# A change to a kernel

A Trainium2 kernel in Tile. Each change is traced through the code before it is run; then its result is given, and at the end why.

## The inputs

The reference program's inputs, by name, type and shape:

~~~text
x: float32 [4096, 256]
adj: float32 [4096, 4096]
L0_gnn_W: float32 [256, 256]
L0_gnn_a: float32 [128, 4]
L0_gnn_bias: float32 [1, 256]
L0_gnn_res_w: float32 [256, 256]
L0_gnn_res_b: float32 [256]
L1_gnn_W1: float32 [64, 256]
L1_gnn_W2: float32 [64, 64]
L1_gnn_W3: float32 [64, 256]
L1_gnn_U1: float32 [2, 256, 256]
L1_gnn_U2: float32 [2, 256, 256]
L1_gnn_ln_g: float32 [256]
L1_gnn_ln_b: float32 [256]
~~~

## The kernel

This version passes the check below. Parts that the changes do not touch are left out, as marked.

~~~python
from contextlib import ExitStack
import concourse.bass as bass
import concourse.tile as tile
from concourse import mybir
from concourse.masks import make_identity
from concourse._compat import with_exitstack
F32 = mybir.dt.float32
I32 = mybir.dt.int32
I16 = mybir.dt.int16
U8 = mybir.dt.uint8
BF16 = mybir.dt.bfloat16
FP8 = mybir.dt.float8e4
AF = mybir.ActivationFunctionType
ALU = mybir.AluOpType
AX = mybir.AxisListType
PSUM = bass.MemoryType.PSUM
DRAM = bass.MemoryType.DRAM
P = 128
D = 256
H = 4
F = 64
DA = 64
STEPS = 2
NEG_SLOPE = -0.2
# ... lines 25 to 31 left out
def rsqrt_of(nc, pool, var, eps, name):
    std = pool.tile(list(var.shape), F32, tag="std", name=f"std{name}")
    nc.scalar.activation(std, var, AF.Sqrt, bias=eps)
# ... lines 35 to 39 left out
def rsqrt_by_exp(nc, eng, pool, var, eps, name):
    def tiny(tag):
        return pool.tile(list(var.shape), F32, tag=tag, name=f"{tag}{name}")
    lv = tiny("lv")
    nc.scalar.activation(lv, var, AF.Ln, bias=eps)
    r = tiny("r0")
    nc.scalar.activation(r, lv, AF.Exp, scale=-0.5)
    v = tiny("v")
    eng.tensor_scalar(v, var, EPS, -0.5, ALU.add, ALU.mult)
    def rest():
        u = tiny("u")
        eng.tensor_tensor(u, r, r, ALU.mult)
        eng.tensor_tensor(u, u, v, ALU.mult)
        r1 = tiny("r1")
        eng.scalar_tensor_tensor(r1, u, 1.5, r, ALU.add, ALU.mult)
        return r1
    return rest
@with_exitstack
def tile_graph_layers(
    ctx: ExitStack,
    tc: tile.TileContext,
    x: bass.AP,
# ... lines 62 to 68 stand in the diff
    W1T: bass.AP,
    W2T: bass.AP,
    W3T: bass.AP,
    U1T: bass.AP,
    U2T: bass.AP,
    ln_g: bass.AP,
    ln_b: bass.AP,
    out: bass.AP,
):
    nc = tc.nc
    N = x.shape[0]
    NT = N // P
    assert N <= 4096 and N % 1024 == 0
    nc.scalar.preload_act_table_set("natural_log_exp_and_others")
    const = ctx.enter_context(tc.tile_pool(name="const", bufs=1))
    dram = ctx.enter_context(tc.tile_pool(name="dram", bufs=1, space=DRAM))
    ident = const.tile([P, P], F32, name="ident")
    make_identity(nc, ident)
    eps = const.tile([P, 1], F32, name="eps")
    nc.gpsimd.memset(eps, EPS)
    xf = const.tile([P, NT, D + 1], F32, name="xf")
    w1 = const.tile([P, 2, DA], F32, name="w1")
    w2 = const.tile([DA, 2, DA], F32, name="w2")
    w3 = const.tile([P, 2, 2, DA], F32, name="w3")
    kT = const.tile([P, N // 2], F32, name="kT")
    def load_weights():
        nc.sync.dma_start(w1, W1T.rearrange("(c p) a -> p c a", p=P))
        for k in range(2):
            nc.sync.dma_start(w2[:, k, :], W2T)
            nc.sync.dma_start(w3[:, :, k, :], W3T.rearrange("(c p) a -> p c a", p=P))
    x1_d = dram.tile([N, D], F32, name="x1_d")
    xf1_d = dram.tile([N, D], F32, name="xf1_d")
    xa2_d = dram.tile([N, D], F32, name="xa2_d")
    src_d = dram.tile([2, H, N], F32, name="src_d")
# ... lines 103 to 113 stand in the diff
        tc, adjT, adj_d, parts_d, w1, w2, w3, kT, U1T, U2T, ln_g, ln_b, ident, eps, xf, x1_d,
        xf1_d, xa2_d, narrow, flag, out,
    )
# ... lines 117 to 124 stand in the diff
        )
WITH_FLAT = (1, 4, 7, 10, 13)
# ... lines 127 to 134 stand in the diff
    NT = N // P
    NB = N // 512
    HN = N // 2
# ... lines 138 to 172 stand in the diff
    nc.sync.dma_start(both[0:1, :], bias)
    nc.sync.dma_start(both[1:2, :], res_b)
    wT = two.tile([P, 2, D], F32, tag="2k", name="wT", bufs=4)
    for m in range(2):
        tp = ps.tile([P, 512], F32, tag="m", name=f"wT{m}")
        for c in range(2):
            nc.tensor.transpose(
                tp[:, c * P : (c + 1) * P], w[:, c, m * P : (m + 1) * P], ident
            )
        nc.vector.tensor_copy(wT[:, m, :], tp[:, :D])
    for c in range(2):
# ... lines 184 to 190 stand in the diff
        cols = slice(c * P, (c + 1) * P)
        nc.vector.tensor_tensor(rw[:, c, cols], rw[:, c, cols], ident, ALU.add)
    v = one.tile([P, NT, H, F], F32, name="v")
# ... lines 194 to 256 stand in the diff
        def sum(self, part):
            if part == 0:
                self.fp = ps.tile([P, 512], F32, tag="m", name="flat")
            hs = slice(0, H) if part == 2 else slice(2 * part, 2 * part + 2)
            at = slice(H, 2 * H) if part == 2 else hs
            for j in self.js:
                nc.tensor.matmul(
                    self.fp[:, at],
                    ones if part == 2 else v[:, j, hs, :].rearrange("p h f -> p (h f)"),
                    factors[:, 1, j, hs],
                    start=j == self.js[0],
                    stop=j == self.js[-1],
                )
        def evict(self):
            nc.scalar.copy(flat_sums[:, 1, :], self.fp[:, H : 2 * H])
            for k in range(2):
# ... lines 273 to 287 stand in the diff
            st = two.tile([P, 6], F32, tag="st", name=f"st{t0}_{q}")
            nc.vector.bn_stats(st, xf[:, t0 + q, :D])
            nc.vector.bn_aggr(mv[:, q, :], st)
        rstd = rsqrt_by_exp(nc, nc.vector, two, mv[:, :, 1], eps, f"g{t0}")
        def rest():
            r = rstd()
            less = two.tile([P, 4], F32, tag="less", name=f"less{t0}")
            nc.vector.scalar_tensor_tensor(less, mv[:, :, 0], -1.0, r, ALU.mult, ALU.mult)
            for q in range(4):
                y = xf[:, t0 + q, :D]
                nc.scalar.activation(
                    y, y, AF.Identity, scale=r[:, q : q + 1], bias=less[:, q : q + 1]
                )
            rows = slice(t0 * P, (t0 + 4) * P)
            nc.sync.dma_start(
                x1_d[rows, :].rearrange("(q p) d -> p q d", p=P), xf[:, t0 : t0 + 4, :D]
            )
        return rest
    def keys(b):
        xt = []
        for c in range(2):
            tp = ps.tile([P, 512], F32, tag="m", name=f"tpk{b}_{c}")
            for q in range(4):
                nc.tensor.transpose(
                    tp[:, q * P : (q + 1) * P], xf[:, b * 4 + q, c * P : (c + 1) * P], ident
                )
            t = two.tile([P, 512], F32, tag="2k", name=f"xk{b}_{c}", bufs=4)
            nc.scalar.copy(t, tp)
            xt.append(t)
        kp = ps.tile([P, 512], F32, tag="m", name=f"kp{b}")
        for c in range(2):
            nc.tensor.matmul(
                kp, w3[:, c].rearrange("p k a -> p (k a)"), xt[c], start=c == 0, stop=c == 1
            )
        half, at = divmod(b, NB // 2)
        rows = slice(half * DA, (half + 1) * DA)
        nc.scalar.copy(kT[rows, at * 512 : (at + 1) * 512], kp[rows, :])
    class Head:
        def __init__(self, half, h):
            self.half, self.h, self.id = half, h, f"{half}_{h}"
            self.cols = slice(half * HN, (half + 1) * HN)
            self.t0 = half * HT
            self.oT, self.op, self.rest = {}, {}, {}
        def load(self):
            def row(tag, k):
                t = two.tile([P, HN], F32, tag=tag, name=f"{tag}{self.id}")
                nc.sync.dma_start(
                    t, src_d[k, self.h : self.h + 1, self.cols].to_broadcast([P, HN])
                )
                return t
            self.src = row("src", 0)
            if by_factors:
                self.away = row("away", 1)
        def evict(self, k):
            t = two.tile([P, 512], F32, tag="2k", name=f"oT{self.id}_{k}", bufs=4)
            if by_factors:
                flat = flat_sums[:, k // 2, self.h : self.h + 1]
                nc.scalar.activation(t, self.acc[k], AF.Identity, bias=flat)
            else:
                nc.scalar.copy(t, self.acc[k])
            self.oT[k] = t
        def transpose(self, k):
            op = ps.tile([P, 512], F32, tag="m", name=f"op{self.id}_{k}")
            oT = self.oT.pop(k)
            self.op[k] = op.rearrange("p (q f) -> p q f", q=4)
            for q in range(4):
                nc.tensor.transpose(self.op[k][:, q, :], oT[:, q * P : (q + 1) * P], ident)
        def invert(self):
            sums = self.op.pop(2).rearrange("p q (b r) -> p q b r", b=HB)
# ... lines 357 to 369 stand in the diff
            self.rest.pop(b)()
        def keys(self, b):
            keys(self.half * HB + b)
    class Piece:
        def __init__(self, head, j):
            self.head, self.j, self.id = head, j, f"{head.id}_{j}"
            self.rows = slice(j * P, (j + 1) * P)
            self.less = by_factors and j % 16 not in WITH_FLAT
        def load(self):
            head = self.head
# ... lines 380 to 407 stand in the diff
        def edges_less(self):
            if self.less:
                self.e = two.tile([P, HN], F32, tag="e", name=f"e{self.id}", bufs=E_BUFS)
                nc.scalar.activation(
                    self.e, self.head.src, AF.Relu, scale=self.factor(0), bias=self.factor(2)
                )
        def others_less(self):
            if self.less:
                self.other = two.tile([P, HN], F32, tag="adj", name=f"other{self.id}", bufs=3)
                nc.scalar.activation(
                    self.other, self.head.away, AF.Identity, bias=self.factor(2)
                )
            else:
                self.other = self.head.away
        def edges(self):
            if not self.less:
                self.e = two.tile([P, HN], F32, tag="e", name=f"e{self.id}", bufs=E_BUFS)
                nc.vector.tensor_scalar(
                    self.e, self.head.src, self.factor(0), self.factor(1), ALU.mult, ALU.max
                )
        def put(self):
            if self.less:
                nc.vector.copy_predicated(self.other, self.mask, self.e)
                self.e = self.other
            else:
                nc.vector.copy_predicated(self.e, self.mask, self.other)
        def exponents(self):
            h = self.head.h
            self.e = two.tile([P, HN], F32, tag="e", name=f"e{self.id}", bufs=E_BUFS)
            e = self.e
            nc.vector.scalar_tensor_tensor(
                e, self.head.src, score[:, self.j, H + h : H + h + 1], self.adj, ALU.add, ALU.mult
            )
            nc.vector.scalar_tensor_tensor(e, e, NEG_SLOPE, e, ALU.mult, ALU.max)
            nc.scalar.activation(e, e, AF.Exp, bias=shift)
        def product(self):
            head, ends = self.head, dict(start=self.j == 0, stop=self.j == NT - 1)
            if self.j == 0:
                head.acc = [
# ... lines 447 to 485 stand in the diff
        plan.append((time, len(plan), part, args))
    def carry_out():
# ... lines 488 to 510 stand in the diff
                at(time - 0.7, piece.turn_mask)
                at(time - 0.6, piece.edges)
                at(time + 0.5, piece.put)
            else:
# ... lines 515 to 522 stand in the diff
            for part in range(3):
                at(time - 15 + 3 * part, flat.sum, part)
            at(time - 4, flat.evict)
        for k in (2, 0, 1):
            at(time - 0.38, head.evict, k)
            at(time + 0.65 + (k + 1) % 3, head.transpose, k)
        at(time + 4.8, head.invert)
# ... lines 530 to 538 stand in the diff
    ):
        carry_out()
CHUNK = 128
TOP = 8
EST = (
    ((4.0, 0.8, 0.8), (8.0, 0.5, 1.2)),
    ((4.0, 1.0, 1.0), (8.0, 0.8, 0.8), (18.0, 0.5, 1.2)),
)
ROUNDS = (3, 8)
SUB = 4
START, SLOPE = 0.2, -2.65
ALONE = 0.04
TOL = 1e-5
@with_exitstack
def nucleus_layer(
    ctx, tc, adjT, adj_d, parts_d, w1, w2, w3, kT, U1T, U2T, ln_g, ln_b, ident, eps, xf, x1_d,
    xf1_d, xa2_d, narrow, flag, out,
):
    nc = tc.nc
    N = out.shape[0]
    NT = N // P
    NB = N // 512
    NC = N // CHUNK
    JC = 4
    one = ctx.enter_context(tc.tile_pool(name="f_one", bufs=1))
    two = ctx.enter_context(tc.tile_pool(name="f_two", bufs=2))
    big = ctx.enter_context(tc.tile_pool(name="f_big", bufs=3))
    tiny = ctx.enter_context(tc.tile_pool(name="f_tiny", bufs=3))
    ps_lg = ctx.enter_context(tc.tile_pool(name="f_lg", bufs=2, space=PSUM))
    ps_tr = ctx.enter_context(tc.tile_pool(name="f_tr", bufs=3, space=PSUM))
    ps_one = ctx.enter_context(tc.tile_pool(name="f_ps", bufs=1, space=PSUM))
    us = []
    for k, u in enumerate((U1T, U2T)):
# ... lines 572 to 576 left out
    nc.sync.dma_start(gb[:, 0, :], ln_g.to_broadcast([P, D]))
    nc.sync.dma_start(gb[:, 1, :], ln_b.to_broadcast([P, D]))
# ... lines 579 to 586 left out
    ones = filled("ones", 1.0)
    def row(name, values):
        t = one.tile([P, len(values)], F32, name=name)
        for k, v in enumerate(values):
            nc.gpsimd.memset(t[:, k : k + 1], v)
        return t
    gains = [
        row(f"gains{n}", [down for _, down, _ in e] + [e[-1][2]]) for n, e in enumerate(EST)
    ]
    aims = [row(f"aims{n}", [aim for aim, _, _ in e]) for n, e in enumerate(EST)]
    xa = one.tile([P, NT, D + 1], F32, name="xa")
    nc.gpsimd.memset(xa[:, :, D : D + 1], 1.0)
    w = one.tile([P, N], F32, name="w")
    p3 = one.tile([P, N], F32, name="p3")
    ident16 = one.tile([P, P], BF16, name="ident16")
    nc.gpsimd.tensor_copy(ident16, ident)
    shorts = xf.rearrange("p t d -> p (t d)").bitcast(BF16)
    xf_parts = [
        shorts[:, : NT * (D + 1)].rearrange("p (t d) -> p t d", d=D + 1),
        shorts[:, NT * (D + 1) : NT * (2 * D + 1)].rearrange("p (t d) -> p t d", d=D),
        p3.bitcast(BF16).rearrange("p (t d) -> p t d", d=D),
    ]
    junk_s = one.tile([P, N // 2], U8, name="junk_s")
    junk_v = one.tile([P, N], U8, name="junk_v")
    all_z = one.tile([P, STEPS * NT, 2], F32, name="all_z")
    all_e = one.tile([P, STEPS * NT], F32, name="all_e")
    all_m = one.tile([P, STEPS * NT], F32, name="all_m")
    all_h = one.tile([P, STEPS * NT], F32, name="all_h")
    nc.gpsimd.memset(all_h, 0.0)
    def transposed(src, name, tag, bufs):
        tp = ps_tr.tile([P, 512], F32, tag="tr", name=f"tp_{name}")
        for c in range(2):
            nc.tensor.transpose(tp[:, c * P : (c + 1) * P], src[:, c * P : (c + 1) * P], ident)
        t = two.tile([P, 2, P], F32, tag=tag, name=f"t_{name}", bufs=bufs)
        nc.scalar.copy(t.rearrange("p c i -> p (c i)"), tp[:, : 2 * P])
        return t
    class Parts:
        def __init__(self, n, i, src):
            self.n, self.i, self.src = n, i, src
        def first(self):
            name = f"{self.n}_{self.i}"
            self.t = two.tile([P, 3, D], BF16, tag="parts", name=f"pt{name}", bufs=1)
            self.r = two.tile([P, D], F32, tag="left_over", name=f"lo{name}", bufs=1)
            nc.scalar.copy(self.t[:, 0, :], self.src)
            nc.gpsimd.tensor_tensor(self.r, self.src, self.t[:, 0, :], ALU.subtract)
        def second(self):
            nc.scalar.copy(self.t[:, 1, :], self.r)
            nc.gpsimd.tensor_tensor(self.t[:, 2, :], self.r, self.t[:, 1, :], ALU.subtract)
            nc.sync.dma_start(parts_d[self.n, self.i * P : (self.i + 1) * P], self.t)
    def load_parts(n):
        if n == 0:
            nc.gpsimd.memset(xf_parts[0][:, :, D : D + 1], 1.0)
        for b in range(NB):
            rows = parts_d[n, b * 512 : (b + 1) * 512].rearrange("(q p) k d -> p q k d", p=P)
            for k in range(3):
                nc.sync.dma_start(xf_parts[k][:, b * 4 : (b + 1) * 4, :D], rows[:, :, k, :])
    def keys(b):
        xt = []
        for c in range(2):
            tp = ps_tr.tile([P, 512], F32, tag="tr", name=f"tpk{b}_{c}")
            for q in range(4):
                nc.tensor.transpose(
                    tp[:, q * P : (q + 1) * P], xa[:, b * 4 + q, c * P : (c + 1) * P], ident
                )
            t = two.tile([P, 512], F32, tag="at", name=f"xkt{b}_{c}", bufs=3)
            if c:
                nc.scalar.copy(t, tp)
            else:
                nc.vector.tensor_copy(t, tp)
            xt.append(t)
        kp = ps_lg.tile([P, 512], F32, tag="lg", name=f"kp{b}")
        for c in range(2):
            nc.tensor.matmul(
                kp, w3[:, c].rearrange("p k a -> p (k a)"), xt[c], start=c == 0, stop=c == 1
            )
        half, at = divmod(b, NB // 2)
        rows = slice(half * DA, (half + 1) * DA)
        nc.vector.tensor_copy(kT[rows, at * 512 : (at + 1) * 512], kp[rows, :])
    class RowTile:
        def __init__(self, n, i):
            self.n, self.i, self.id = n, i, f"{n}_{i}"
            self.cur = xa if n else xf
            self.at = n * NT + i
            self.est = EST[n]
        def tiny(self, tag, cols=1, bufs=None):
            return tiny.tile([P, cols], F32, tag=tag, name=f"{tag}{self.id}", bufs=bufs)
        def front_transpose(self):
            self.xt = transposed(self.cur[:, self.i, :], f"x{self.id}", "xt", 3)
        def front_q1(self):
            qp = ps_one.tile([P, 512], F32, tag="misc", name=f"qp{self.id}")
            for c in range(2):
                nc.tensor.matmul(
                    qp[:DA, :P], w1[:, c, :], self.xt[:, c, :], start=c == 0, stop=c == 1
                )
            self.q1 = two.tile([DA, P], F32, tag="q1", name=f"q1_{self.id}", bufs=1)
            nc.scalar.copy(self.q1, qp[:DA, :P])
        def front_q(self):
# ... lines 684 to 688 left out
            nc.scalar.copy(self.q, qp[:, :P])
        def logits(self, pair):
            if pair == 0:
                if self.n == 0 and self.i % 4 == 3:
                    self.p = p3
                else:
                    self.p = big.tile([P, N], F32, tag="p", name=f"p{self.id}")
                self.cand = two.tile([P, NC * TOP], F32, tag="cand", name=f"c{self.id}", bufs=3)
            at = slice(pair * 512, (pair + 1) * 512)
            lps = []
            for half in range(2):
                lp = ps_lg.tile([P, 512], F32, tag="lg", name=f"lp{self.id}_{pair}_{half}")
                rows = slice(half * DA, (half + 1) * DA)
                nc.tensor.matmul(lp, self.q[rows, :], kT[rows, at], start=True, stop=True)
                lps.append(lp)
            for half, lp in enumerate(lps):
                b = half * (NB // 2) + pair
                nc.scalar.copy(self.p[:, b * 512 : (b + 1) * 512], lp)
        def tops(self, src, b):
            for c in range(b * 4, (b + 1) * 4):
                nc.vector.max(
                    self.cand[:, c * TOP : (c + 1) * TOP], src[:, c * CHUNK : (c + 1) * CHUNK]
                )
        def top(self):
            self.ntop = self.tiny("ntop")
            src = self.p if self.n else self.cand
# ... lines 715 to 718 left out
        def spread(self, k):
            cols = slice(k * N // 2, (k + 1) * N // 2)
            nc.scalar.activation(
# ... lines 722 to 724 left out
                bias=self.htop,
                scale=0.5,
                accum_out=self.sums[:, 2 * k : 2 * k + 1],
            )
        def exp(self, k):
            cols = slice(k * N // 2, (k + 1) * N // 2)
            nc.scalar.activation(
# ... lines 732 to 734 left out
                bias=self.ntop,
# ... lines 736 to 777 left out
        def under(self, dst, sub=1):
            src = self.cand if self.n == 0 else self.p
            src = src[:, : src.shape[1] // sub]
# ... lines 781 to 878 left out
        def cut(self, k):
            for c in range(k * NC // 4, (k + 1) * NC // 4):
                cols = slice(c * CHUNK, (c + 1) * CHUNK)
# ... lines 882 to 884 left out
            cols = slice(k * N // 4, (k + 1) * N // 4)
# ... lines 886 to 899 left out
            at = two.tile([P, 512], F32, tag="at", name=f"at{self.id}_{b}", bufs=3)
# ... lines 901 to 919 left out
            self.ax = two.tile([P, D + 1], F32, tag="rows", name=f"ax{self.id}", bufs=3)
# ... lines 921 to 932 left out
    class Mix:
# ... lines 934 to 936 left out
        def load(self, jc):
# ... lines 938 to 940 left out
            js, cols = slice(jc * JC * P, (jc + step) * JC * P), slice(self.i * P, (self.i + 1) * P)
# ... lines 942 to 954 left out
        def times(self, a, j, start=False, stop=False):
            parts = xf_parts if self.in_parts else [xf]
            for k, part in enumerate(parts):
                cols = D if k else D + 1
# ... lines 959 to 965 left out
        def mix(self, jc):
            if jc == 0:
                self.rp = ps_one.tile([P, 512], F32, tag="rp", name=f"rp{self.id}")
# ... lines 969 to 972 left out
        def evict(self):
            self.times(ident16 if self.in_parts else ident, self.i, stop=True)
            self.fx = two.tile([P, D + 1], F32, tag="rows", name=f"fx{self.id}", bufs=3)
            nc.scalar.copy(self.fx, self.rp[:, : D + 1])
        def done(self):
            rr = tiny.tile([P, 1], F32, tag="rr", name=f"rr{self.id}")
            nc.vector.reciprocal(rr, self.fx[:, D : D + 1])
            rows = self.fx[:, :D]
# ... lines 981 to 988 left out
        def out_load(self):
            rows = slice(self.i * P, (self.i + 1) * P)
            self.xa2 = two.tile([P, D], F32, tag="xa2", name=f"xa2b{self.id}", bufs=1)
            nc.sync.dma_start(self.xa2, xa2_d[rows, :])
        def out_load_f(self):
            rows = slice(self.i * P, (self.i + 1) * P)
# ... lines 995 to 997 left out
        def out_load_x(self):
            rows = slice(self.i * P, (self.i + 1) * P)
            self.res = two.tile([P, D], F32, tag="res", name=f"res{self.id}", bufs=1)
            nc.sync.dma_start(self.res, x1_d[rows, :])
        def out_transpose(self, k):
            src = xa[:, self.i, :D] if k == 2 else (self.xf1, self.fx[:, :D], None, self.xa2)[k]
# ... lines 1004 to 1024 left out
        def scale(self):
# ... lines 1026 to 1044 left out
    def at(time, part, *args):
        plan.append((time, len(plan), part, args))
# ... lines 1047 to 1052 left out
    T2 = dict(
        top=0.433, spread0=0.586, spread1=0.520, exp0=0.718, exp1=0.588, scalars=0.753,
# ... lines 1055 to 1060 left out
        for _, _, part, args in sorted(plan, key=lambda e: e[:2]):
# ... lines 1062 to 1081 left out
    def place_first(t, time):
# ... lines 1083 to 1104 left out
        parts = Parts(0, t.i, xf[:, t.i, :D])
# ... lines 1106 to 1161 left out
        time = 0.0
# ... lines 1163 to 1196 left out
):
    nc = tc.nc
    N = out.shape[0]
    NT = N // P
    NB = N // 512
    JC = 4
    one = ctx.enter_context(tc.tile_pool(name="n_one", bufs=1))
    two = ctx.enter_context(tc.tile_pool(name="n_two", bufs=2))
    three = ctx.enter_context(tc.tile_pool(name="n_three", bufs=3))
    tiny = ctx.enter_context(tc.tile_pool(name="n_tiny", bufs=8))
    ps_lg = ctx.enter_context(tc.tile_pool(name="n_lg", bufs=2, space=PSUM))
    ps_tr = ctx.enter_context(tc.tile_pool(name="n_tr", bufs=2, space=PSUM))
    ps_one = ctx.enter_context(tc.tile_pool(name="n_ps", bufs=1, space=PSUM))
# ... lines 1210 to 1233 left out
    def keys(cur, n):
        for b in range(NB):
            xt = one.tile([P, 2, 512], F32, tag="xkt", name=f"xkt{n}_{b}")
# ... lines 1237 to 1251 left out
            half, at = divmod(b, NB // 2)
            rows = slice(half * DA, (half + 1) * DA)
            nc.vector.tensor_copy(kT[rows, at * 512 : (at + 1) * 512], kp[rows, :])
    class RowTile:
# ... lines 1256 to 1275 left out
        def front_logits(self):
            self.p = three.tile([P, N], F32, tag="p", name=f"p{self.id}")
            for b in range(NB):
                half, at = divmod(b, NB // 2)
                rows = slice(half * DA, (half + 1) * DA)
# ... lines 1281 to 1285 left out
        def front_exp(self):
            top = tiny.tile([P, 1], F32, tag="top", name=f"top{self.id}")
# ... lines 1288 to 1343 left out
        def product(self):
            self.ap = ps_one.tile([P, 512], F32, tag="ap", name=f"ap{self.id}")
            for b in range(NB):
                tp = ps_tr.tile([P, 512], F32, tag="tr", name=f"tpa{self.id}_{b}")
                for q in range(4):
                    nc.tensor.transpose(
                        tp[:, q * P : (q + 1) * P],
                        self.p[:, (b * 4 + q) * P : (b * 4 + q + 1) * P],
                        ident,
                    )
                at = three.tile([P, 512], F32, tag="at", name=f"at{self.id}_{b}")
                nc.scalar.copy(at, tp)
                for q in range(4):
                    j = b * 4 + q
                    nc.tensor.matmul(
# ... lines 1359 to 1362 left out
                        stop=j == NT - 1,
                    )
        def product_out(self):
# ... lines 1366 to 1372 left out
            nc.scalar.activation(dst, self.ap[:, :D], AF.Copy, scale=rs)
        def out_products(self):
            i, s = self.i, self.id
            self.res = two.tile([P, D], F32, tag="res", name=f"res{s}", bufs=3)
            nc.sync.dma_start(self.res, x1_d[i * P : (i + 1) * P, :])
            parts = [
                (us[0][:, 0], transposed(xf[:, i, :], f"f1{s}", "f1t", 1)),
                (us[0][:, 1], transposed(self.xf2, f"f2{s}", "f2t", 1)),
                (us[1][:, 0], self.xt),
# ... lines 1382 to 1384 left out
            for k, (u, t) in enumerate(parts):
# ... lines 1386 to 1393 left out
        def stats(self, h, name):
# ... lines 1395 to 1398 left out
            return mv, rsqrt_of(nc, tiny, mv[:, 1:2], eps, name)
        def out_norm1(self):
            self.h = two.tile([P, D], F32, tag="h", name=f"h{self.id}")
            nc.vector.tensor_tensor(self.h, self.zp[:, :D], self.res, ALU.add)
            self.mv, self.rest = self.stats(self.h, f"a{self.id}")
        def out_norm2(self):
# ... lines 1405 to 1409 left out
            nc.vector.tensor_tensor(h, h, gb[:, 1, :], ALU.add)
            nc.vector.tensor_tensor(h, h, self.res, ALU.add)
# ... lines 1412 to 1418 left out
    def diffuse(pair):
        i0, s = pair[0].i, pair[0].id
        cols = slice(i0 * P, (i0 + 2) * P)
        for t in pair:
            t.rp = ps_one.tile([P, 512], F32, tag=f"rp{t.i % 2}", name=f"rp{t.id}")
        for jc in range(NT // JC):
            adj = two.tile([P, JC, 2 * P], F32, tag="adj", name=f"adj{s}_{jc}")
            nc.sync.dma_start(
                adj,
                adjT[jc * JC * P : (jc + 1) * JC * P, cols].rearrange("(j p) i -> p j i", p=P),
            )
            for jj in range(JC):
                j = jc * JC + jj
                for k, t in enumerate(pair):
                    nc.tensor.matmul(
                        t.rp[:, : D + 1],
                        adj[:, jj, k * P : (k + 1) * P],
                        xf[:, j, :],
# ... lines 1437 to 1439 left out
        for t in pair:
            nc.tensor.matmul(t.rp[:, : D + 1], ident, xf[:, t.i, :], start=False, stop=True)
    def diffuse_out(pair):
        for t in pair:
            rr = tiny.tile([P, 1], F32, tag="rr", name=f"rr{t.id}")
            nc.vector.reciprocal(rr, t.rp[:, D : D + 1])
            t.xf2 = two.tile([P, D], F32, tag="xf2", name=f"xf2_{t.id}", bufs=4)
            nc.scalar.activation(t.xf2, t.rp[:, :D], AF.Copy, scale=rr)
            if t.n < STEPS - 1:
                nc.sync.dma_start(xf1_d[t.i * P : (t.i + 1) * P, :], t.xf2)
    for n in range(STEPS):
        last = n == STEPS - 1
        if n:
            for b in range(NB):
                nc.sync.dma_start(
                    xf[:, b * 4 : (b + 1) * 4, :D],
                    xf1_d[b * 512 : (b + 1) * 512, :].rearrange("(q p) d -> p q d", p=P),
                )
        keys(xa if n else xf, n)
        tiles = [RowTile(n, i) for i in range(NT)]
        t0 = tiles[0]
        for part in (
            t0.front_transpose, t0.front_q1, t0.front_q, t0.front_logits, t0.front_exp, t0.front_scale
        ):
            part()
        diffuse(tiles[:2])
        diffuse_out(tiles[:2])
        running = None
        for s in range(NT + 3):
            at = {}
            def place(k, part):
                at.setdefault(k, []).append(part)
            if 0 <= s - 2 < NT:
                t = tiles[s - 2]
# ... lines 1474 to 1479 left out
            if last and 0 <= s - 3 < NT:
                place(1, tiles[s - 3].out_store)
            if s + 1 < NT:
                t = tiles[s + 1]
                if (s + 1) % 2 == 0:
                    pair = tiles[s + 1 : s + 3]
# ... lines 1486 to 1494 left out
            running = tiles[s].search() if s < NT else None
            for k in range(HALF):
                for part in at.get(k, ()):
                    part()
                if running is not None:
                    next(running)
                if before is not None:
                    next(before, None)
            if before is not None:
                assert next(before, None) is None
                tiles[s - 1].select()
def kernel(**inputs):
    import numpy as np
    import concourse.bacc as bacc
    from concourse.bass_utils import run_bass_kernel_spmd
    g = {k: np.asarray(a) for k, a in inputs.items()}
    x, W = g["x"], g["L0_gnn_W"]
    arrays = {
        "x": x,
# ... lines 1514 to 1520 stand in the diff
        "W1T": g["L1_gnn_W1"].T,
        "W2T": g["L1_gnn_W2"].T,
        "W3T": g["L1_gnn_W3"].T,
        "U1T": g["L1_gnn_U1"].transpose(0, 2, 1),
        "U2T": g["L1_gnn_U2"].transpose(0, 2, 1),
        "ln_g": g["L1_gnn_ln_g"].reshape(1, D),
        "ln_b": g["L1_gnn_ln_b"].reshape(1, D),
    }
    arrays = {f"in_{k}": np.ascontiguousarray(a) for k, a in arrays.items()}
    nc = bacc.Bacc("TRN2", target_bir_lowering=False, num_devices=1)
    args = [
        nc.dram_tensor(k, a.shape, mybir.dt.from_np(a.dtype), kind="ExternalInput").ap()
        for k, a in arrays.items()
    ]
    args.append(nc.dram_tensor("out_y", x.shape, F32, kind="ExternalOutput").ap())
    with tile.TileContext(nc) as tc:
        tile_graph_layers(tc, *args)
    r = run_bass_kernel_spmd(nc, [arrays], core_ids=[0])
    return r.results[0]["out_y"]
~~~

## The check

Each version is built for the chip and then run in the instruction-level simulator with its race detector on. The run must end, and the outputs must be finite and agree with the reference within bounds. A version can fail by a data race, a semaphore race, a deadlock, NaN or inf, wrong values, a read of memory that it has not written, or a refusal by the build. The simulator fills memory that was never written with NaN and refuses most reads of bytes that still belong to an earlier tile. Tile gives a tile its slot at its first write; tiles of one tag take their slots in the order in which the code first writes them, while other ready work may be reordered; a deadlock over slots is found when the kernel is built.

## Change 1, to the kernel above

~~~diff
--- before.py
+++ after.py
@@ -62,7 +62,7 @@
     xT: bass.AP,
     adjT: bass.AP,
     W: bass.AP,
-    aT: bass.AP,
+    a: bass.AP,
     bias: bass.AP,
     res_w: bass.AP,
     res_b: bass.AP,
@@ -103,11 +103,10 @@
     mask_d = dram.tile([N, N], U8, name="mask_d")
     adj_d = dram.tile([N, N], FP8, name="adj_d")
     parts_d = dram.tile([STEPS, N, 3, D], BF16, name="parts_d")
-    load_weights()
     narrow = const.tile([P, 1], F32, name="narrow")
     graph_attention(
-        tc, x, xT, adjT, W, aT, bias, res_w, res_b, ident, eps, w3, kT, xf, x1_d, src_d, mask_d, adj_d,
-        narrow,
+        tc, x, xT, adjT, W, a, bias, res_w, res_b, ident, eps, w3, kT, xf, x1_d, src_d, mask_d, adj_d,
+        narrow, load_weights,
     )
     flag = const.tile([P, 1], I32, name="flag")
     nucleus_layer(
@@ -117,8 +116,8 @@
     missed = nc.values_load(flag[0:1, 0:1], min_val=0, max_val=STEPS * N)
     with tc.If(missed != 0):
         graph_attention(
-            tc, x, xT, adjT, W, aT, bias, res_w, res_b, ident, eps, w3, kT, xf, x1_d, src_d, mask_d, adj_d,
-            None,
+            tc, x, xT, adjT, W, a, bias, res_w, res_b, ident, eps, w3, kT, xf, x1_d, src_d, mask_d, adj_d,
+            None, None,
         )
         nucleus_general(
             tc, adjT, w1, w2, w3, kT, U1T, U2T, ln_g, ln_b, ident, eps, xf, x1_d, xf1_d, out
@@ -127,8 +126,8 @@
 BITS_OF_ONES = 0x38383838
 @with_exitstack
 def graph_attention(
-    ctx, tc, x, xT, adjT, W, aT, bias, res_w, res_b, ident, eps, w3, kT, xf, x1_d, src_d, mask_d, adj_d,
-    narrow,
+    ctx, tc, x, xT, adjT, W, a, bias, res_w, res_b, ident, eps, w3, kT, xf, x1_d, src_d, mask_d, adj_d,
+    narrow, load_more,
 ):
     nc = tc.nc
     N = x.shape[0]
@@ -138,35 +137,36 @@
     HT = HN // P
     HB = HN // 512
     E_BUFS = 4
+    MASK_BUFS = 9
     by_factors = narrow is not None
     one = ctx.enter_context(tc.tile_pool(name="g_one", bufs=1))
     two = ctx.enter_context(tc.tile_pool(name="g_two", bufs=2))
     ps_acc = ctx.enter_context(tc.tile_pool(name="g_acc", bufs=1, space=PSUM))
     ps = ctx.enter_context(tc.tile_pool(name="g_ps", bufs=5, space=PSUM))
-    def shorten(half, b):
-        rows, cols = slice(b * 512, (b + 1) * 512), slice(half * HN, (half + 1) * HN)
+    def shorten(b):
+        rows, cols = slice(b * 512, (b + 1) * 512), slice(HN, N)
         nc.gpsimd.dma_start(adj_d[rows, cols], adjT[rows, cols])
-    if by_factors:
-        for b in range(3):
-            shorten(0, b)
+    turn = one.tile([P, 1], U8, name="turn")
     nc.gpsimd.memset(xf[:, :, D : D + 1], 1.0)
     xT_r = xT.rearrange("(c p) n -> p c n", p=P)
-    def load_xT(b, name):
-        t = two.tile([P, 2, 512], F32, tag="xt", name=f"{name}{b}")
+    def load_xT(b):
+        if b % 4 > 1:
+            t = kT[:, b % 2 * 1024 : (b % 2 + 1) * 1024].rearrange("p (c n) -> p c n", c=2)
+        else:
+            t = two.tile([P, 2, 512], F32, tag="xt", name=f"xt{b}")
         nc.sync.dma_start(t, xT_r[:, :, b * 512 : (b + 1) * 512])
         return t
     w = one.tile([P, 2, D + 2 * H], F32, name="w")
     nc.sync.dma_start(w[:, :, :D], W.rearrange("(c p) d -> p c d", p=P))
-    av = one.tile([P, 2, 2 * H], F32, name="av")
+    both_a = one.tile([P, 2, H], F32, name="both_a")
+    for m in range(2):
+        nc.sync.dma_start(both_a[m * F : (m + 1) * F], a.rearrange("(k f) h -> f k h", k=2))
+    av = one.tile([P, 2, 2, H], F32, name="av")
     nc.vector.memset(av, 0.0)
     for h in range(H):
         rows = slice((h % 2) * F, (h % 2 + 1) * F)
-        for k in range(2):
-            nc.sync.dma_start(
-                av[rows, h // 2, k * H + h : k * H + h + 1],
-                aT[h : h + 1, k * F : (k + 1) * F].rearrange("o f -> f o"),
-            )
-    xts = [load_xT(b, "xt") for b in range(2)]
+        nc.vector.tensor_copy(av[rows, h // 2, :, h : h + 1], both_a[rows, :, h : h + 1])
+    xts = {b: load_xT(b) for b in range(4)}
     rw = one.tile([P, 2, D], F32, name="rw")
     nc.sync.dma_start(rw, res_w.rearrange("(c p) d -> p c d", p=P))
     both = one.tile([2, D], F32, name="both")
@@ -184,7 +184,7 @@
         wp = ps.tile([P, 512], F32, tag="m", name=f"wav{c}")
         for m in range(2):
             nc.tensor.matmul(
-                wp[:, : 2 * H], wT[:, m, c * P : (c + 1) * P], av[:, m, :], start=m == 0, stop=m == 1
+                wp[:, : 2 * H], wT[:, m, c * P : (c + 1) * P], av[:, m].rearrange("p k h -> p (k h)"), start=m == 0, stop=m == 1
             )
         nc.vector.tensor_copy(w[:, c, D:], wp[:, : 2 * H])
     for c in range(2):
@@ -194,63 +194,91 @@
     ones = one.tile([P, P], F32, name="ones")
     nc.gpsimd.memset(ones, 1.0)
     score = one.tile([P, NT, 2 * H], F32, name="score")
-    for b in range(NB):
-        cols = slice(b * 512, (b + 1) * 512)
-        xt = xts[b] if b < len(xts) else load_xT(b, "xt")
-        sp = ps.tile([P, 512], F32, tag="m", name=f"sp{b}")
-        for c in range(2):
-            nc.tensor.matmul(sp[:H, :], w[:, c, D : D + H], xt[:, c, :], start=c == 0, stop=c == 1)
-        for k, slope in enumerate((1.0 - NEG_SLOPE, -NEG_SLOPE) if by_factors else (None,)):
-            row = two.tile([H, 512], F32, tag="2k", name=f"row{b}_{k}", bufs=4)
-            if by_factors:
-                nc.scalar.activation(row, sp[:H, :], AF.Exp, scale=slope)
-            else:
-                nc.scalar.copy(row, sp[:H, :])
-            nc.sync.dma_start(src_d[k, :, cols], row)
-        for q in range(4):
-            t = b * 4 + q
-            vp = ps.tile([P, 512], F32, tag="m", name=f"vp{t}")
-            for c in range(2):
-                nc.tensor.matmul(
-                    vp[:, : D + 2 * H],
-                    xt[:, c, q * P : (q + 1) * P],
-                    w[:, c, :],
-                    start=c == 0,
-                    stop=c == 1,
-                )
-            nc.scalar.copy(v[:, t].rearrange("p h f -> p (h f)"), vp[:, :D])
-            nc.vector.tensor_copy(score[:, t, :], vp[:, D : D + 2 * H])
-    ext = one.tile([P, 4 * H], F32, name="ext")
-    by_col = score.rearrange("p t k -> p k t")
-    nc.vector.tensor_reduce(ext[:, : 2 * H], by_col, AX.X, ALU.max)
-    nc.vector.tensor_reduce(ext[:, 2 * H :], by_col, AX.X, ALU.min, negate=True)
-    ext_all = one.tile([P, 4 * H], F32, name="ext_all")
-    nc.gpsimd.partition_all_reduce(ext_all, ext, P, bass.bass_isa.ReduceOp.max)
-    e4 = ext_all.rearrange("p (s k h) -> p s k h", s=2, k=2)
     top = one.tile([P, 1], F32, name="top")
     if by_factors:
         factors = one.tile([P, 2, NT, H], F32, name="factors")
-        for k, slope in enumerate((1.0, NEG_SLOPE)):
-            nc.scalar.activation(factors[:, k], score[:, :, H:], AF.Exp, scale=slope)
         minus_flat = one.tile([P, NT, H], F32, name="minus_flat")
-        nc.vector.tensor_scalar(minus_flat, factors[:, 1], -1.0, None, ALU.mult)
         flat_sums = one.tile([P, 2, H], F32, name="flat_sums")
-        size = one.tile([P, 2, H], F32, name="size")
-        nc.vector.tensor_tensor(size, e4[:, 0], e4[:, 1], ALU.max)
-        bound = one.tile([P, H], F32, name="bound")
-        nc.vector.scalar_tensor_tensor(
-            bound, size[:, 0, :], 1.0 - NEG_SLOPE, size[:, 1, :], ALU.mult, ALU.add
-        )
-        nc.vector.tensor_reduce(top, bound, AX.X, ALU.max)
-        nc.vector.tensor_scalar(narrow, top, 60.0, None, ALU.is_le)
     else:
-        tot = one.tile([P, 2, H], F32, name="tot")
-        nc.vector.tensor_tensor(tot, e4[:, :, 0, :], e4[:, :, 1, :], ALU.add)
-        nc.vector.tensor_scalar(tot[:, 1, :], tot[:, 1, :], -NEG_SLOPE, None, ALU.mult)
-        nc.vector.tensor_reduce(top, tot, AX.XY, ALU.max)
         shift = one.tile([P, 1], F32, name="shift")
-        nc.vector.tensor_scalar(shift, top, -1.0, 60.0, ALU.mult, ALU.add)
-        nc.vector.tensor_scalar(shift, shift, 0.0, None, ALU.min)
+    def sources(half):
+        sp = ps.tile([P, 512], F32, tag="m", name=f"sp{half}")
+        for c in range(2):
+            for q in range(4):
+                nc.tensor.matmul(
+                    sp[q * 32 : (q + 1) * 32, :],
+                    w[:, c, D + 2 * H - 32 : D + 2 * H],
+                    xts[half * 4 + q][:, c, :],
+                    start=c == 0,
+                    stop=c == 1,
+                    tile_position=(0, q * 32),
+                )
+        for k, slope in enumerate((1.0 - NEG_SLOPE, -NEG_SLOPE) if by_factors else (None,)):
+            row = two.tile([P, 512], F32, tag="2k", name=f"row{half}_{k}", bufs=4)
+            if by_factors:
+                nc.scalar.activation(row, sp, AF.Exp, scale=slope)
+            else:
+                nc.scalar.copy(row, sp)
+            for q in range(4):
+                b = half * 4 + q
+                nc.sync.dma_start(
+                    src_d[k, :, b * 512 : (b + 1) * 512], row[q * 32 + 32 - 2 * H : q * 32 + 32 - H, :]
+                )
+    def project(t):
+        vp = ps.tile([P, 512], F32, tag="m", name=f"vp{t}")
+        xt, q = xts[t // 4], t % 4
+        for c in range(2):
+            nc.tensor.matmul(
+                vp[:, : D + 2 * H],
+                xt[:, c, q * P : (q + 1) * P],
+                w[:, c, : D + 2 * H],
+                start=c == 0,
+                stop=c == 1,
+            )
+        nc.scalar.copy(v[:, t].rearrange("p h f -> p (h f)"), vp[:, :D])
+        nc.vector.tensor_copy(score[:, t, :], vp[:, D : D + 2 * H])
+    def residual(t):
+        rp = ps.tile([P, 512], F32, tag="m", name=f"rp{t}")
+        xt, q = xts[t // 4], t % 4
+        for c in range(2):
+            nc.tensor.matmul(
+                rp[:, :D], xt[:, c, q * P : (q + 1) * P], rw[:, c, :], start=c == 0, stop=False
+            )
+        nc.tensor.matmul(rp[:, :D], ones[:2, :], both, start=False, stop=True)
+        nc.scalar.copy(xf[:, t, :D], rp[:, :D])
+        if q == 3:
+            if t + 13 < NT:
+                b = t // 4 + 4
+                xts[b] = load_xT(b)
+            if by_factors:
+                ts = slice(t - 3, t + 1)
+                for k, slope in enumerate((1.0, NEG_SLOPE)):
+                    nc.scalar.activation(factors[:, k, ts], score[:, ts, H:], AF.Exp, scale=slope)
+                nc.vector.tensor_scalar(minus_flat[:, ts], factors[:, 1, ts], -1.0, None, ALU.mult)
+    def bounds():
+        ext = one.tile([P, 4 * H], F32, name="ext")
+        by_col = score.rearrange("p t k -> p k t")
+        nc.vector.tensor_reduce(ext[:, : 2 * H], by_col, AX.X, ALU.max)
+        nc.vector.tensor_reduce(ext[:, 2 * H :], by_col, AX.X, ALU.min, negate=True)
+        ext_all = one.tile([P, 4 * H], F32, name="ext_all")
+        nc.gpsimd.partition_all_reduce(ext_all, ext, P, bass.bass_isa.ReduceOp.max)
+        e4 = ext_all.rearrange("p (s k h) -> p s k h", s=2, k=2)
+        if by_factors:
+            size = one.tile([P, 2, H], F32, name="size")
+            nc.vector.tensor_tensor(size, e4[:, 0], e4[:, 1], ALU.max)
+            bound = one.tile([P, H], F32, name="bound")
+            nc.vector.scalar_tensor_tensor(
+                bound, size[:, 0, :], 1.0 - NEG_SLOPE, size[:, 1, :], ALU.mult, ALU.add
+            )
+            nc.vector.tensor_reduce(top, bound, AX.X, ALU.max)
+            nc.vector.tensor_scalar(narrow, top, 60.0, None, ALU.is_le)
+        else:
+            tot = one.tile([P, 2, H], F32, name="tot")
+            nc.vector.tensor_tensor(tot, e4[:, :, 0, :], e4[:, :, 1, :], ALU.add)
+            nc.vector.tensor_scalar(tot[:, 1, :], tot[:, 1, :], -NEG_SLOPE, None, ALU.mult)
+            nc.vector.tensor_reduce(top, tot, AX.XY, ALU.max)
+            nc.vector.tensor_scalar(shift, top, -1.0, 60.0, ALU.mult, ALU.add)
+            nc.vector.tensor_scalar(shift, shift, 0.0, None, ALU.min)
     class Flat:
         def __init__(self):
             self.js = [j for j in range(NT) if j % 16 not in WITH_FLAT]
@@ -273,15 +301,6 @@
                 src = self.fp[k * F : (k + 1) * F, k:H:2]
                 for half in range(2):
                     nc.scalar.copy(flat_sums[half * F : (half + 1) * F, 0, k:H:2], src)
-    def residual(t, xt):
-        rp = ps.tile([P, 512], F32, tag="m", name=f"rp{t}")
-        q = t % 4
-        for c in range(2):
-            nc.tensor.matmul(
-                rp[:, :D], xt[:, c, q * P : (q + 1) * P], rw[:, c, :], start=c == 0, stop=False
-            )
-        nc.tensor.matmul(rp[:, :D], ones[:2, :], both, start=False, stop=True)
-        return rp
     def normalise(t0):
         mv = two.tile([P, 4, 2], F32, tag="mv", name=f"mv{t0}")
         for q in range(4):
@@ -357,13 +376,14 @@
             self.rden = two.tile([P, 4, HB, 1], F32, tag="rden", name=f"rden{self.id}")
             nc.vector.reciprocal(self.rden, sums[:, :, :, 0:1])
         def add(self, b):
-            o3 = self.op[b // 2]
-            for q in range(4):
-                y = xf[:, self.t0 + b * 4 + q, self.h * F : (self.h + 1) * F]
-                part = o3[:, q, (b % 2) * F : (b % 2 + 1) * F]
-                nc.vector.scalar_tensor_tensor(
-                    y, part, self.rden[:, q, b, :], y, ALU.mult, ALU.add
-                )
+            part = self.op[b // 2][:, :, (b % 2) * F : (b % 2 + 1) * F]
+            t = two.tile([P, 4, F], F32, tag="part", name=f"part{self.id}_{b}")
+            nc.vector.tensor_tensor(
+                t, part, self.rden[:, :, b, :].to_broadcast([P, 4, F]), ALU.mult
+            )
+            tiles = slice(self.t0 + b * 4, self.t0 + (b + 1) * 4)
+            y = xf[:, tiles, self.h * F : (self.h + 1) * F]
+            nc.vector.tensor_tensor(y, y, t, ALU.add)
         def normalise(self, b):
             self.rest[b] = normalise(self.t0 + b * 4)
         def normalise_rest(self, b):
@@ -380,28 +400,28 @@
             if not by_factors:
                 self.adj = two.tile([P, HN], F32, tag="adj", name=f"adj{self.id}", bufs=3)
                 nc.sync.dma_start(self.adj, adjT[self.rows, head.cols])
-        def load_masks(self):
-            head = self.head
-            if self.j % 4 == 0:
-                self.masks = two.tile([P, 4, HN], U8, tag="masks", name=f"masks{self.id}")
-                src = mask_d if head.h else adj_d.bitcast(U8)
-                nc.sync.dma_start(self.masks, self.four(src))
-            self.mask = self.lead.masks[:, self.j % 4, :]
-        def four(self, dram):
-            rows = slice(self.lead.j * P, (self.lead.j + 4) * P)
-            return dram[rows, self.head.cols].rearrange("(k p) n -> p k n", p=P)
+        def load_mask(self):
+            head, edges = self.head, adj_d[self.rows, self.head.cols]
+            self.mask = two.tile([P, HN], U8, tag="mask", name=f"mask{self.id}", bufs=MASK_BUFS)
+            if head.h and not self.less:
+                nc.sync.dma_start(self.mask, mask_d[self.rows, head.cols])
+            elif head.h or head.half:
+                nc.sync.dma_start(self.mask.bitcast(FP8), edges)
+            else:
+                nc.gpsimd.dma_start(self.mask.bitcast(FP8), adjT[self.rows, head.cols])
+        def store_edges(self):
+            if self.head.h == 0 and self.head.half == 0:
+                nc.sync.dma_start(adj_d[self.rows, self.head.cols], self.mask.bitcast(FP8))
         def shorten(self):
             b, other = divmod((self.head.h - 1) * NT + self.j, 3 * NT // NB)
             if self.head.half == 0 and b >= 0 and other == 0:
                 nc.gpsimd.tensor_copy(turn, self.mask[:, 0:1])
-                shorten(1, b)
+                shorten(b)
         def turn_mask(self):
-            if self.head.h == 0:
-                if not self.less:
-                    words = self.mask.bitcast(I32)
-                    nc.vector.tensor_scalar(words, words, BITS_OF_ONES, None, ALU.bitwise_xor)
-                if self.j % 4 == 3:
-                    nc.sync.dma_start(self.four(mask_d), self.lead.masks)
+            if self.head.h == 0 and not self.less:
+                words = self.mask.bitcast(I32)
+                nc.vector.tensor_scalar(words, words, BITS_OF_ONES, None, ALU.bitwise_xor)
+                nc.sync.dma_start(mask_d[self.rows, self.head.cols], self.mask)
         def factor(self, k):
             h = self.head.h
             return (minus_flat if k == 2 else factors[:, k])[:, self.j, h : h + 1]
@@ -447,39 +467,19 @@
                     ps_acc.tile([P, 512], F32, tag=f"acc{k}", name=f"acc{head.id}_{k}")
                     for k in range(3)
                 ]
-            def sums():
-                for b in range(HB):
-                    nc.tensor.matmul(
-                        head.acc[2][b * 32 : (b + 1) * 32, :],
-                        ones[:, :32],
-                        self.e[:, b * 512 : (b + 1) * 512],
-                        tile_position=(0, b * 32),
-                        **ends,
-                    )
-            if self.j % 2:
-                sums()
-            for b in range(HB):
-                half = b % 2 * F
+            parts = [
+                (b // 2, 64 * (b % 2) + f, v[:, self.j, head.h, f : f + 32], b)
+                for b in range(HB)
+                for f in (0, 32)
+            ] + [(2, 32 * b, ones[:, :32], b) for b in range(HB)]
+            for k, at, weights, b in parts:
                 nc.tensor.matmul(
-                    head.acc[b // 2][half : half + F, :],
-                    v[:, self.j, head.h, :],
+                    head.acc[k][at : at + 32, :],
+                    weights,
                     self.e[:, b * 512 : (b + 1) * 512],
-                    tile_position=(0, half),
+                    tile_position=(0, at),
                     **ends,
                 )
-            if self.j % 2 == 0:
-                sums()
-        def residual(self):
-            head = self.head
-            if head.h == 0 and self.j % 2 == 0:
-                t = head.t0 + self.j // 2
-                if t % 4 == 0:
-                    head.xt = load_xT(t // 4, "xr")
-                self.rp = residual(t, head.xt)
-        def residual_evict(self):
-            head = self.head
-            if head.h == 0 and self.j % 2 == 0:
-                nc.scalar.copy(xf[:, head.t0 + self.j // 2, :D], self.rp[:, :D])
     heads = [Head(half, h) for half in range(2) for h in range(H)]
     plan = []
     def at(time, part, *args):
@@ -488,23 +488,24 @@
         for _, _, part, args in sorted(plan, key=lambda e: e[:2]):
             part(*args)
         plan.clear()
-    turn = one.tile([P, 1], U8, name="turn")
-    def shorten_rest():
-        nc.gpsimd.tensor_copy(turn, factors[:, 0, 0, 0:1])
-        for b in range(3, NB):
-            shorten(0, b)
     time = 0
-    if by_factors:
-        at(-7, shorten_rest)
+    if load_more is not None:
+        at(-20, nc.gpsimd.tensor_copy, turn, xts[3][:, 1, 0:1])
+        at(2, load_more)
+    at(-19.5, sources, 0)
+    for t in range(NT):
+        when = t - 12 if by_factors else t / NT - 19
+        at(when, project, t)
+        at(when + 0.01, residual, t)
+    at(NT - 8 if by_factors else -17, sources, 1)
+    at(NT + 20 if by_factors else -16, bounds)
     for head in heads:
         at(max(time - 12, -6), head.load)
         for j in range(NT):
             piece = Piece(head, j)
-            if j % 4 == 0:
-                lead = piece
-            piece.lead = lead
             if by_factors:
-                at(time - (4.2 if j % 4 == 0 else 2.0), piece.load_masks)
+                at(time - 7.0, piece.load_mask)
+                at(time - 4.5, piece.store_edges)
                 at(time - 2.0, piece.shorten)
                 at(time - 1.6, piece.edges_less)
                 at(time - 1.2, piece.others_less)
@@ -515,8 +516,6 @@
                 at(time - 3.0, piece.load)
                 at(time + 0.5, piece.exponents)
             at(time + 0.6, piece.product)
-            at(time + 0.65, piece.residual)
-            at(time + 4.3, piece.residual_evict)
             time += 1
         if by_factors and head is heads[0]:
             flat = Flat()
@@ -530,9 +529,10 @@
         for b in range(HB):
             at(time + 4.9 + b, head.add, b)
             if head.h == H - 1:
-                at(time + 5.2 + b, head.normalise, b)
-                at(time + 6.2 + b, head.normalise_rest, b)
-                at(time + 7.3 + b, head.keys, b)
+                k = b if head.half else 3 * b
+                at(time + 5.2 + k, head.normalise, b)
+                at(time + 6.2 + k, head.normalise_rest, b)
+                at(time + 7.3 + k, head.keys, b)
     engines = mybir.EngineType
     with tc.manual_schedule(
         engines={engines.PE, engines.Activation, engines.DVE, engines.Pool}
@@ -1514,7 +1514,7 @@
         "xT": x.T,
         "adjT": g["adj"].T,
         "W": W.reshape(D, F, H).transpose(0, 2, 1).reshape(D, D),
-        "aT": g["L0_gnn_a"].T,
+        "a": g["L0_gnn_a"],
         "bias": g["L0_gnn_bias"],
         "res_w": g["L0_gnn_res_w"],
         "res_b": g["L0_gnn_res_b"].reshape(1, D),
~~~

### Trace

**Step 1. The hunks in order.**
- Signature: `aT` becomes `a`; `load_weights` is passed down as `load_more` (`None` in the fallback).
- `MASK_BUFS = 9`. `shorten` keeps only columns `HN:N`. `turn` moves up.
- `load_xT` puts blocks 2, 3, 6, 7 in `kT` and the others in tag `xt`. `av` is built from `both_a`.
- The upfront loop over blocks becomes `sources` and `project`, and the code after it `bounds`; with `residual`, all are placed in the plan.
- `Head.add` becomes two `tensor_tensor` with tile `part`.
- Masks are per piece (tag `mask`), with a new `store_edges`.
- `product` uses 32-column weights.
- Plan: `sources` at -19.5 and NT - 8, `project(t)` at t - 12, `bounds` at NT + 20, and new times for the normalise parts.
- The host passes `a`.

**Step 2. Sizes.** `sources(1)` indexes `xts[4]` to `xts[7]`, so the code means NB = 8, N = 4096, NT = 32, HN = 2048. `kT` is `[128, 2048]`. Its halves of 1024 floats view as `[P, 2, 512]`, which fits.

**Step 3. Is `av` the same?** For h = 3, `rows` is 64:128 and `both_a[64:128, :, 3:4]` holds a[k*64+f, 3]. It goes to `av[64:128, 1, :, 3:4]`, which flattens to column k*4+3. That matches the old column `k * H + h`, with start partitions equal on both sides.

**Step 4. Does `sources` pick the right columns?** The weights are w columns 232:264. Column D = 256 is index 24 within them, and `row[q*32+24 : q*32+28]` takes exactly the four source scores. The four outputs share a bank with interleaved `start=True`. The Trainium skill's PSUM page says that a first matmul clears bits only in the quadrants it writes, so quadrants 0 to 3 do not disturb each other.

**Step 5. Lifetimes of the xT blocks.** `residual(t)` loads the next block at q == 3 if `t + 13 < NT`: t = 3, 7, 11, 15 give b = 4, 5, 6, 7, and t = 19 gives 32 < 32, false. Block 4 follows the last use of block 0 (`sources(0)`, `project(3)`, `residual(3)`). Blocks 6 and 7 overwrite `kT` halves after residuals 11 and 15. `sources(1)` at 24 comes after the load at 3.01. `keys` first writes `kT` near 128 + 7.3, long after. In the fallback, projections run from -19 to just under -18 and `sources(1)` at -17, again in order.

**Step 6. Masks.** Piece j loads at j - 7 and its last `put` is at j + 0.5. Load j takes the slot of j - 9, whose `put` stands at j - 8.5, earlier in the plan, so nine slots give no cycle. For half 0, h = 0 the load is `nc.gpsimd.dma_start(self.mask.bitcast(FP8), adjT[...])`, a cast on the software path, which that path allows. `store_edges` at j - 4.5 saves the bytes before `turn_mask` at j - 0.7 flips them. Head 1 reads piece j at 25 + j, after both stores. Pieces that are `less` read `adj_d`; the others read `mask_d`, which the same j wrote.

**Step 7. Is the second half of `adj_d` complete?** `divmod((h-1)*32+j, 12)` gives b = 0 to 7. Block 7 starts at index 84, h = 3, j = 20, time 96 + 20 - 2 = 114. The first read of half 1 is at 128 - 7 = 121. All eight blocks are issued by then and the tile's dependences carry the wait.

**Step 8. `product` and `add`.** With b = 1, f = 32, the output rows are 96:128 with `tile_position=(0, 96)` and weights `v[..., 32:64]`, the same mapping as before. The sums stay at rows 32b. `add` has one PSUM input (`part`) and a broadcast of `rden` from `[P,4,1]`; y gains part times rden as before. Both operands are legal on VectorE.

**Step 9. Readers of the moved `project` work: the pieces.** Piece j reads `v[:, j]` at j + 0.6, written at j - 12. `factors[:, :, ts]` is written by `residual` of the group's last tile, at most at j + 3 - 12 + 0.01, while `edges_less` reads at j - 1.6. These are in order.

**Step 10. The other reader: `Flat`.** Previously `v` and all of `factors` were filled before the plan. Now the last writes are `project(30)` at 18, `project(31)` at 19, and `factors[:, k, 28:32]` from `residual(31)` at 19.01. The unchanged lines place `at(time - 15 + 3 * part, flat.sum, part)` after head 0, where time = 32, so the three parts stand at 17, 20 and 23.

Does part 0 need the late tiles? `self.js = [j for j in range(NT) if j % 16 not in WITH_FLAT]` keeps 28 (12), 30 (14) and 31 (15); 29 is excluded. At time 17 the projections reach t = 29 at most, and factors exist only through group 24:28, since `residual(27)` ran at 15.01. Part 0's matmuls take `v[:, j, hs, :]` and `factors[:, 1, j, hs]` for j = 28, 30, 31. `factors` of all three and `v` of 30 and 31 have no writer yet.

**Step 11. Could scheduling move the read later?** `carry_out` sorts by time and calls the parts in that order, so the reads are traced before the writes. Dependences follow trace order: the later writes wait for these reads, not the reverse. PE is also under `manual_schedule`. The misorder is therefore certain rather than a race. `v` and `factors` are single tiles of `g_one`, and no earlier write to those bytes is printed.

**Step 12. Remaining places.** Parts 1 and 2 at 20 and 23 come after 19.01 and are sound. `bounds` at 52 reads a full `score`, and `narrow` comes before its use in the next layer. `load_more` at 2 precedes `keys`. The masks grow by 2 KiB and `part` adds 2 KiB; the total is left open.

**Step 13. Weighing.** One fault is certain on every schedule: `flat.sum(0)` at 17 reads tiles 28 to 31 before `project` and `residual` fill them. The memory holds its initial NaN, so the failure should show as a read of unwritten memory at those matmuls; NaN in `flat_sums` and the outputs would only follow from it. No earlier fault was found.

Verdict before the run: it reads memory that it has not written, or goes out of bounds (chance of passing: 4 in 100).

### Result

The version read memory that it had not written, or went out of bounds.

~~~text
RuntimeError: Attempt to read data for sbuf tensor factors_141 (id: 27) accessed memory that's uninitialized
~~~

## Trying a fix

Step 10 found this. `factors_141` is the `factors` tile that `flat.sum` part 0 reads at 17; group 28:32 is filled only at 19.01. Moving the three sums past that, before `flat.evict` at 28, supplies the order and leaves the projection schedule as the change set it.

~~~diff
--- before.py
+++ after.py
@@ -521,5 +521,5 @@
             flat = Flat()
             for part in range(3):
-                at(time - 15 + 3 * part, flat.sum, part)
+                at(time - 12 + 3 * part, flat.sum, part)
             at(time - 4, flat.evict)
         for k in (2, 0, 1):
~~~

The sums now stand at 20, 23 and 26, after `project(31)` at 19 and `residual(31)` at 19.01, and before `flat.evict` at 28. No tile is added, and `flat` holds its PSUM slot for a shorter stretch of the plan; `sources(1)` at 24 still finds other slots of the five. The remaining risk is a fault that the first one hid, in the mask traffic, the new `tile_position` groups or a left-out line. Chance of passing: 86 in 100.

The patched version passed the check.

The run confirms that moving the three sums to 20, 23 and 26 clears the refused read; the patched version was not run on a chip. The patch cures the fault, since every `project` and `residual` entry now comes before the first sum. It gives up only the early place of the sums in the PE order. Placing the last `project` and `residual` entries before 17 would be another place to mend.

## Why change 1 failed

The rule, from the check's statement, is that a version can fail by a read of memory that it has not written. In the passing kernel the same `flat.sum` line was protected because all of `v` and `factors` were filled before the plan ran. The matmul for 28 fails on `factors` alone, as `v` for 28 was written at 16.

On a chip (not run) the early sums would take leftover SBUF bytes, and `flat_sums` would be wrong, since Tile makes the late writes wait for the early reads. That is harm.

The trace in hindsight. The forecast before the first run was right, and step 10 decided it by setting `flat.sum` at 17 against `residual(31)` at 19.01. Step 13 is false in "reads tiles 28 to 31 before `project` and `residual` fill them": only 28, 30 and 31 are read, and `project(28)` had already run at 16. The load of block 7 at 3.01 in step 5, the slot of `j - 9` in step 6 and `shorten` block 7 at 114 against 121 in step 7 hold. The patched version keeps the `kT` staging, the nine mask slots and the new `product`, so the check raises nothing against them. The space total was left open.

To carry over. When a change moves the filling of a tile from before a timed plan into entries of that plan, compare each unchanged entry that reads the tile with the last first-time write of the bytes that it reads. This includes entries that read many pieces at once, not only the per-piece readers.
